# A change to a kernel

A Trainium2 kernel in raw Bass. Each change is traced through the code before it is run; then its result is given, and at the end why.

## The inputs

From the reference program:

~~~python
kernel_name = 'mk_seq_postln_d1_jaxref_r8_3904c6'
_drawn_inputs = setup_inputs
def setup_inputs(seed: int=0):
    np.random.seed(seed)
    _w = jnp.asarray
    def _L0_attn_setup():
        import jax, jax.numpy as jnp
        import numpy as np
        D_MODEL, N_HEADS, BATCH, SEQ = (128, 16, 2, 256)
        def get_freqs(seq, n_dim):
            inv_freq = 1.0 / 10000.0 ** (jnp.arange(0, n_dim, 2, dtype=jnp.float32) / n_dim)
            pos = jnp.arange(seq, dtype=jnp.float32)
            return pos[:, None] * inv_freq[None, :]
        def rope(x, freq):
            cos = jnp.cos(freq)[None, :, None, :]
            sin = jnp.sin(freq)[None, :, None, :]
            x1, x2 = (x[..., ::2], x[..., 1::2])
            r1 = x1 * cos - x2 * sin
            r2 = x1 * sin + x2 * cos
            return jnp.stack([r1, r2], axis=-1).reshape(x.shape)
        key = jax.random.key(seed)
        ks = jax.random.split(key, 5)
        w_scale = 0.01
        return {'x': jax.random.normal(ks[0], (BATCH, SEQ, D_MODEL), dtype=jnp.float32), 'qw': jax.random.normal(ks[1], (D_MODEL, D_MODEL), dtype=jnp.float32) * w_scale, 'kw': jax.random.normal(ks[2], (D_MODEL, D_MODEL), dtype=jnp.float32) * w_scale, 'vw': jax.random.normal(ks[3], (D_MODEL, D_MODEL), dtype=jnp.float32) * w_scale, 'ow': jax.random.normal(ks[4], (D_MODEL, D_MODEL), dtype=jnp.float32) * w_scale}
    _L0_attn_in = _L0_attn_setup()
    def _L0_ffn_setup():
        import jax, jax.numpy as jnp
        import numpy as np
        B, S, D, F, E, K = (4, 256, 128, 512, 4, 2)
        key = jax.random.key(seed)
        k = jax.random.split(key, 6)
        x = jax.random.normal(k[0], (B, S, D), jnp.float32)
        router_w = jax.random.normal(k[1], (D, E), jnp.float32) * D ** (-0.5)
        router_b = jnp.zeros((E,), jnp.float32)
        w1 = jax.random.normal(k[2], (E, D, F), jnp.float32) * 0.02
        w3 = jax.random.normal(k[3], (E, D, F), jnp.float32) * 0.02
        w2 = jax.random.normal(k[4], (E, F, D), jnp.float32) * 0.02
        return {'x': x, 'router_w': router_w, 'router_b': router_b, 'w1': w1, 'w3': w3, 'w2': w2}
    _L0_ffn_in = _L0_ffn_setup()
    _d = {'L0_attn_x': _L0_attn_in['x'], 'L0_attn_qw': _L0_attn_in['qw'], 'L0_attn_kw': _L0_attn_in['kw'], 'L0_attn_vw': _L0_attn_in['vw'], 'L0_attn_ow': _L0_attn_in['ow'], 'L0_ffn_router_w': _L0_ffn_in['router_w'], 'L0_ffn_router_b': _L0_ffn_in['router_b'], 'L0_ffn_w1': _L0_ffn_in['w1'], 'L0_ffn_w3': _L0_ffn_in['w3'], 'L0_ffn_w2': _L0_ffn_in['w2']}
    _x0 = _d['L0_attn_x']
    _d['L0_attn_x'] = jax.random.normal(jax.random.fold_in(jax.random.key(seed), 1), (2, 1024, 128), dtype=_x0.dtype)
    del _x0
    return _d
def setup_inputs(seed=0):
    import zlib
    import numpy as np
    out = dict(_drawn_inputs(seed))
    spreads = {'L0_ffn_router_b': (0.0, 0.8)}
    factors = {'L0_attn_qw': 8.0,
     'L0_attn_kw': 8.0,
     'L0_attn_vw': 8.0,
     'L0_attn_ow': 8.0,
     'L0_ffn_router_w': 8.0,
     'L0_ffn_w1': 6.408,
     'L0_ffn_w3': 6.392,
     'L0_ffn_w2': 6.372}
    for name, (base, spread) in spreads.items():
        noise = np.random.default_rng([zlib.crc32(name.encode()), seed]).standard_normal(out[name].shape)
        drawn = base * np.exp(spread * noise) if base else spread * noise
        out[name] = jnp.asarray(drawn.astype(out[name].dtype))
    for name, factor in factors.items():
        out[name] = (out[name] * factor).astype(out[name].dtype)
    return out
~~~

## The kernel

This version passes the check below. Parts that the changes do not touch are left out, as marked.

~~~python
from contextlib import ExitStack
import numpy as np
import concourse.bass as bass
from concourse import mybir
F32 = mybir.dt.float32
F32R = mybir.dt.float32r
BF16 = mybir.dt.bfloat16
ALU = mybir.AluOpType
ACT = mybir.ActivationFunctionType
AX = mybir.AxisListType
P = 128
B, S, D = 2, 1024, 128
H = 16
DH = D // H
E, F = 4, 512
T = B * S
EPS = 1e-5
GH = 4
QD = P // GH
NG = H // GH
GROUPS = B * NG
CH = 512
NC = S // CH
CHUNKS = T // CH
TI = CH // P
NPR = 2
HR = P // NPR
QB = P // NPR
NB = CH // QB
KT = S // P
# ... lines 31 to 34 left out
KROWS = PRODUCTS * DH
# ... lines 36 to 42 left out
S_UNITS = [(j // NB, prs, j, half) for j in range(S // QB) for half in range(j // NB + 1)
# ... lines 44 to 46 left out
def t_heads(c, kt):
    return 2 if CH - t_off(c, kt) > CH // 2 else GH
T_TILES = [(c, kt) for c in range(NC) for kt in range(TI * (c + 1))]
T_UNITS = [(c, kt, h) for c, kt in T_TILES for h in range(GH // t_heads(c, kt))]
T_END = [sum(u[:2] in T_TILES[:t + 1] for u in T_UNITS) for t in range(len(T_TILES))]
NS = len(S_UNITS)
NT = len(T_UNITS)
SEG_S = [sum(u[0] == c for u in S_UNITS) for c in range(NC)]
SEG_T = [sum(u[0] == c for u in T_UNITS) for c in range(NC)]
NPV = len(T_TILES)
SB = 3
# ... lines 58 to 67 stand in the diff
LATE_AT = [(0, at) for at in (2, 4, 6, 8, 14, 16, 18, 20, 22, 24, 29, 32, 36)] \
    + [(1, at) for at in (2, 4, 6, 8, 10, 12, 14, 16, 18, 21, 24, 27, 30, 33, 36)]
assert len(LATE_AT) == LATE_STEPS * 4
# ... lines 71 to 76 left out
def stage_plan(with_s, with_t):
# ... lines 78 to 82 left out
        return sum(60 + t_heads(c, kt) * (CH - t_off(c, kt)) for (c, kt, _), _ in units)
    plan = []
    done_s = 0
# ... lines 86 to 92 stand in the diff
                plan.append(("T", *T_UNITS[T_AT.index(done_s)], 1))
            if done_s in PV_AT:
                plan.append(("PV", 0, PV_AT.index(done_s), 1))
            plan.append(("S", *unit))
            done_s += 1
            if done_s == SEG_S[0] + 3:
                plan.append(("MROWS", 0))
# ... lines 100 to 104 left out
    for x, ((c, kt, h), ahead) in enumerate(t_units):
        at = T_UNITS.index((c, kt, h)) + NT * ahead
        plan.append(("T", c, kt, h, ahead))
        if not with_s and at in C_AT:
            plan.append(("C", C_AT.index(at)))
        part = min(1, t_work(t_units[S_LATE:x + 1]) / max(1, t_work(t_units[S_LATE:len(t_units) - S_EARLY])))
        while done_s < len(s_units) and s_work(s_units[:done_s + 1]) <= part * s_work(s_units):
            plan.append(("S", *s_units[done_s]))
            done_s += 1
        if with_t and at - lag + 1 in T_END:
            plan += pv(T_END.index(at - lag + 1))
        if with_t and at == MROWS_AT:
            plan.append(("MROWS", NC - 1))
        if with_s and with_t and at == MROWS0_AT:
            plan.append(("MROWS", 0))
    assert done_s == len(s_units)
# ... lines 121 to 125 left out
    plan.append(("END",))
# ... lines 127 to 130 left out
def steady_plan(order, done=0):
    s_units, small = iter(S_UNITS), iter([("MROWS", NC - 1), ("MROWS", 0)])
    t_units = iter([(*u, 0) for u in T_UNITS[T_END[done]:]] + [(*u, 1) for u in T_UNITS[:T_END[0]]])
    tiles, use, plan = iter(T_TILES[done + 1 if done else 0:]), iter(range(len(order))), []
    for letter in order:
        if letter == "s":
            plan.append(("S", *next(s_units)))
# ... lines 138 to 152 left out
STAGES = [PROLOGUE, FIRST] + [STEADY] * (GROUPS - 2) + [LAST]
JOBS = [(s, step) for s, plan in enumerate(STAGES) for step in plan if step[0] in ("S", "MROWS")]
JOB = {x: i for i, x in enumerate(JOBS)}
NJOBS = len(JOBS)
LAST_JOBS = sum(s < GROUPS for s, _ in JOBS)
def last_score(s, c):
    return JOB[s, ("S", *S_UNITS[sum(SEG_S[:c + 1]) - 1])]
PIECE = 3 * E * F // (GROUPS - 2)
# ... lines 161 to 169 left out
def next_steps(n, i):
    r = n - NEXT_AT
    return [(i + 1 + r // UNITS, r % UNITS)] if i + 1 + r // UNITS < CHUNKS else []
assert C_STEPS <= UNITS and EO_STEP + UNITS >= Z_STEP
def transformer_block(nc, x_tok, x_feat, qw, kw, vw, ow, router_w, router_b, w_all,
# ... lines 175 to 177 left out
    with ctx:
        def sb(name, shape, dt=F32):
            return ctx.enter_context(nc.sbuf_tensor(name, shape, dt))
        def sem(name):
            return ctx.enter_context(nc.semaphore(name))
        def ps(name, *banks):
            return ctx.enter_context(nc.psum_tensor(name, [P, *banks, CH], F32))
        low = [ps(f"bank{i}") for i in range(2)]
        t_bank = [ps(f"t_bank{i}", 2) for i in range(TB)]
        o_bank, small_bank = ps("o_bank"), ps("small_bank")
        bank = [*low, *(t[:, i, :] for t in t_bank for i in range(2)), o_bank, small_bank]
        job_bank = [low[0], low[1], small_bank]
        def halves(ch, e):
            parts = 2 if (ch, e) == (CHUNKS - 1, E - 1) else 1
            return [slice(k * CH // parts, (k + 1) * CH // parts) for k in range(parts)]
        def ring(s, step):
            return small_bank if s == GROUPS else job_bank[JOB[s, step] % SB]
# ... lines 195 to 201 stand in the diff
        tri = sb("tri", [P, 2, E * E])
        wqk = sb("wqk", [P, 4, D])
        wv, wo = sb("wv", [P, D]), sb("wo", [P, D])
        rw, rb = sb("rw", [P, E]), sb("rb", [P, E])
        xT = sb("xT", [P, T])
        x_res = sb("x_res", [P, T // P, D])
        w_raw = sb("w_raw", [P, PIECE])
        w_hi, w_lo = sb("w_hi", [P, 3 * E * F], F32R), sb("w_lo", [P, 3 * E * F], F32R)
        by_sb = sb("by_sb", [P, 2, 2, CH])
        by_cos, by_sin = by_sb[:, 0, :, :], by_sb[:, 1, :, :]
        roped = sb("roped", [P, 2, CH])
        q_flat = [sb(f"q_op{u}", [P, NPR * S], F32R) for u in range(2)]
        q_op = [flat[:, :].bitcast(BF16).rearrange("p (c k i q) -> p c k i q", c=NC, i=2, q=QB) for flat in q_flat]
        k_flat = [sb(f"k_op{u}", [P, NPR * S // 2], F32R) for u in range(2)]
        k_op = [flat[:, :].bitcast(BF16).rearrange("p (r t) -> p r t", r=NPR) for flat in k_flat]
        v_op = [sb(f"v_op{u}", [P, KT, GH, QD]) for u in range(2)]
        num = sb("num", [P, PB, GH, CH])
        early = num[:, 0:PB - 1, :, :].rearrange("p i h t -> p (i h t)").bitcast(BF16)\
            .rearrange("p (n r t) -> p n r t", n=2 * CHUNKS, r=PARTS)
# ... lines 221 to 224 left out
        def rope_part(n, r):
            if n < 2 * NC:
                return early[:, n, r, :]
            if r == PARTS - 1:
                return late_third[:, n - PROJ_FIRST, :]
            return late_turn[n - PROJ_FIRST][1].bitcast(BF16)[:, r * CH:(r + 1) * CH]
        maxima = sb("maxima", [P, 2, NPR, S // QB])
# ... lines 232 to 238 stand in the diff
        causal, masked_s = resid, (x1_tw, mg_t, x1_w)
        x1_hi = [q_flat[0][:, ch * CH:(ch + 1) * CH] for ch in range(CHUNKS)]
        x1_lo = [k_flat[ch // 2][:, ch % 2 * CH:(ch % 2 + 1) * CH] for ch in range(CHUNKS)]
        stats, y_stats = (sb(n, [P, TI, 6]) for n in ("stats", "y_stats"))
        mv, y_mv = (sb(n, [P, TI, 2]) for n in ("mv", "y_mv"))
        veps, rstd, y_veps, y_rstd = (sb(n, [P, TI]) for n in ("veps", "rstd", "y_veps", "y_rstd"))
        minus_half = sb("minus_half", [P, TI])
        logits = sb("logits", [P, TI, E])
# ... lines 247 to 253 stand in the diff
        z_sb = num[:, 2, 1, :].rearrange("p (i d) -> p i d", i=TI)
        gate_rows = [turns_sb[:, :, :].rearrange("p n (h t) -> p (n h) t", t=CH), num[:, 3, :, :]]
        ld_v, ld_res, ld_small = (sem(n) for n in ("ld_v", "ld_res", "ld_small"))
        ld_proj = [sem(f"ld_proj_{x}") for x in "qk"]
        ld_tab = [sem(f"ld_tab{c}") for c in range(NC)]
        ld_x = [sem(f"ld_x{ch}") for ch in range(CHUNKS)]
        ld_w = sem("ld_w")
        zeros_stored = sem("zeros_stored")
        ops_filled = sem("ops_filled")
        q_loaded = [[sem(f"q_loaded{u}{c}") for c in range(NC)] for u in range(2)]
        k_loaded = [[sem(f"k_loaded{u}{c}") for c in range(NC)] for u in range(2)]
        v_laid = [sem(f"v_laid{u}") for u in range(2)]
        rot_ready, proj_ready, turned, roped_ready, rest_ready = (sem(n) for n in (
            "rot_ready", "proj_ready", "turned", "roped_ready", "rest_ready"))
        part_ready = [sem(f"part_ready{r}") for r in range(PARTS)]
        late_turned, late_step, late_ready = sem("late_turned"), sem("late_step"), sem("late_ready")
        parts_stored = [[sem(f"parts_stored{i}{x}") for x in "qk"] for i in range(CHUNKS)]
        v_proj, v_cleared, v_copied = (sem(n) for n in ("v_proj", "v_cleared", "v_copied"))
        job_ready, job_read = sem("job_ready"), sem("job_read")
        t_ready, t_exped = sem("t_ready"), sem("t_exped")
        masked, pv_done, o_copied = sem("masked"), sem("pv_done"), sem("o_copied")
        heads_in = [sem(f"heads_in{b}") for b in range(B)]
        max_split, max_joined, split_step, ident_cast = sem("max_split"), sem("max_joined"), sem("split_step"), sem("ident_cast")
        rows_loaded = [sem(f"rows_loaded{c}") for c in range(NC)]
        dve_step = sem("dve_step")
        w_split, w_hi_done, causal_cleared = sem("w_split"), sem("w_hi_done"), sem("causal_cleared")
# ... lines 280 to 287 stand in the diff
        f_w2 = sem("f_w2")
        c_step, f_step = sem("c_step"), sem("f_step")
        f_var, f_rstd, f_z = sem("f_var"), sem("f_rstd"), sem("f_z")
        out_stored = sem("out_stored")
        def load_table(eng, c):
            cols = slice(c * CH, (c + 1) * CH)
            eng.dma_start(cos_sb[:, cols], cos_t[:, cols]).then_inc(ld_tab[c], 16)
            eng.dma_start(sin_sb[:, cols], sin_t[:, cols]).then_inc(ld_tab[c], 16)
        def load_q(eng, n, u, c):
            for h in range(GH):
                pr, i = divmod(h, 2)
                at = (n * GH + h) * DH
                eng.dma_start(q_op[u][i * HR:i * HR + KROWS, c, pr * NB:(pr + 1) * NB, i, :],
                              q_dram[at:at + DH, :, c * CH:(c + 1) * CH].rearrange("d r t -> (d r) t"))\
# ... lines 302 to 305 left out
        def load_k(eng, n, u, c):
            cols = slice(c * CH, (c + 1) * CH)
            by_pair = k_dram[n * GH * DH:(n + 1) * GH * DH, :, cols].rearrange("(p i d) r t -> i (d r) p t", p=NPR, i=2)
            for i in range(2):
                eng.dma_start(k_op[u][i * HR:i * HR + KROWS, :, cols], by_pair[i, :, :, :]).then_inc(k_loaded[u][c], 16)
        block = ctx.enter_context(nc.Block())
# ... lines 312 to 318 stand in the diff
                    load_table(sp, 1)
            sp.sem_inc(out_stored, 16)
            sp.wait_ge(causal_cleared, 1)
            for dst, src in ((ident[:, :], ident_d), (causal[:, CH - QB:CH], mask_d)):
                sp.dma_start(dst, src).then_inc(ld_small, 16)
# ... lines 324 to 326 left out
            def store(n):
                ch, is_k = divmod(n, 2)
                b, c = divmod(ch, NC)
                dram = k_dram if is_k else q_dram
                for part, (first, end, step) in enumerate((Q_AT, K_AT)[is_k]):
                    copies = len(range(first, end, step))
                    if n < PROJ_FIRST:
                        sp.wait_ge(part_ready[part], n + 1)
                    else:
                        sp.wait_ge(late_ready, n - PROJ_FIRST + 1)
# ... lines 337 to 346 left out
            for n in range(2, 2 * NC):
# ... lines 348 to 355 left out
            def send_rows(s, step, to):
                c = step[1]
                sp.wait_ge(job_read, SB + JOB[s, step] + 1)
# ... lines 359 to 366 left out
            for dst, src in ((wo[:, :], ow), (rw[:, :], router_w),
                             (tri[:, :, :], tri_d), (rb[:, :], router_b.partition_broadcast(P))):
                sp.dma_start(dst, src).then_inc(ld_small, 16)
            def gather_heads(n):
                b, g = divmod(n, NG)
                sp.wait_ge(o_copied, 1 + NC * (n + 1))
# ... lines 373 to 379 stand in the diff
                v = 1 - u
# ... lines 381 to 389 stand in the diff
                        if s + 1 == NG:
                            for ch in range(NC, CHUNKS):
                                for stored in parts_stored[ch]:
                                    sp.wait_ge(stored, PARTS * 16)
                        load_q(sp, s + 1, v, 0)
                        if s == 2:
                            for block_n in range(PROJ_FIRST, 2 * CHUNKS):
                                store(block_n)
                    if step == ("T", 1, TI, 0, 0):
                        sp.wait_ge(t_ready, NT * n + T_END[2 * TI - 1])
# ... lines 400 to 420 stand in the diff
                sp.dma_start(out[ch * CH:ch * CH + tiles * P, :].rearrange("(t p) d -> p t d", p=P), z_sb[:, 0:tiles, :])\
# ... lines 422 to 428 stand in the diff
                    continue
                store_out(ch - 1)
            store_out(CHUNKS - 1)
            sp.wait_ge(out_stored, 16 * (CHUNKS + 1) + 16)
        @block.gpsimd
        def _(pool):
# ... lines 435 to 438 left out
            def third_part(n):
                pool.wait_ge(part_ready[1], n + 1)
                pool.tensor_tensor(rope_part(n, 2), roped[:, n % 2, :], rope_part(n, 1),
                                   ALU.subtract).then_inc(part_ready[2], 1)
            def late_block(k):
                n, r = PROJ_FIRST + k // LATE_STEPS, k % LATE_STEPS
                at = n - PROJ_FIRST
                cols = slice(n // 2 % NC * CH, (n // 2 % NC + 1) * CH)
                by_cos, by_sin = late_turn[at]
                if r == 0:
                    pool.wait_ge(late_turned, at + 1)
                    ins = pool.tensor_tensor(by_cos, by_cos, cos_sb[:, cols], ALU.mult)
                if r == 1:
                    ins = pool.tensor_tensor(by_sin, by_sin, sin_sb[:, cols], ALU.mult)
                if r >= 2:
                    pool.wait_ge(late_step, k)
                if k == LATE_STEPS - 1:
                    pool.wait_ge(part_ready[2], PROJ_FIRST)
# ... lines 457 to 471 left out
            def lay_v(g, b, u):
                pool.tensor_copy(v_op[u][:, :, :, 0:DH],
                                 v_tok[:, bass.ds(b * KT, KT), bass.ds(g * GH * DH, GH * DH)]
                                 .rearrange("p k (h d) -> p k h d", h=GH)).then_inc(v_laid[u], 1)
            def split_max(s, c):
# ... lines 477 to 483 left out
                else:
                    pool.wait_ge(job_read, SB + last_score(s, c) + 1)
# ... lines 486 to 492 left out
            def stage(plan, n, u, split=False):
                done = 0
                for step in plan:
                    if step[0] == "S":
# ... lines 497 to 499 left out
                        if (n + 1, done) in LATE_AT:
                            late_block(LATE_AT.index((n + 1, done)))
                    if 0 <= n < GROUPS - 1 and step == ("T", 1, 1, 0, 0):
                        pool.wait_ge(pv_done, PB + NPV * n)
                        lay_v((n + 1) % NG, (n + 1) // NG, u)
# ... lines 505 to 508 left out
                    if step[0] != "T":
                        continue
                    _, c, kt, h, ahead = step
                    if kt >= TI * c and h + 1 == GH // t_heads(c, kt):
                        t = T_TILES.index((c, kt))
# ... lines 514 to 516 left out
                        pool.affine_select(out=tile, in_=tile, compare_op=ALU.is_ge, fill=0.0, base=0,
                                           pattern=[[0, GH], [1, P]], channel_multiplier=-1)\
                            .then_inc(masked, 1)
                    if split and step == ("T", 1, 0, 1, 0):
                        pool.wait_ge(w_hi_done, n)
# ... lines 522 to 529 stand in the diff
            stage(PROLOGUE, -1, 0)
            for n in range(GROUPS - 1):
                stage(STAGES[n + 1], n, 1 - n % 2, split=n > 0)
# ... lines 533 to 536 left out
            def experts(ch, n):
                if 1 <= n <= UNITS and not (ch == CHUNKS - 1 and n == UNITS):
# ... lines 539 to 547 left out
            stage(LAST, GROUPS - 1, 0)
# ... lines 549 to 552 left out
            for i in range(0, CHUNKS - 1):
# ... lines 554 to 558 left out
                        between(*step)
            for n in range(HEAD, Z_STEP + 1):
                experts(CHUNKS - 1, n)
# ... lines 562 to 567 stand in the diff
            for i in (0, 2):
                act.wait_ge(ld_proj[i // 2], 16)
                pair = wqk[:, i, :].rearrange("p (n two) -> p n two", two=2)
                turn = wqk[:, i + 1, :].rearrange("p (n two) -> p n two", two=2)
                act.activation(turn[:, :, 0], pair[:, :, 1], ACT.Copy, scale=-1.0)
                act.activation(turn[:, :, 1], pair[:, :, 0], ACT.Copy).then_inc(rot_ready, 1)
            def copy_v(ch):
                act.wait_ge(v_proj, ch + 1)
                act.activation(v_tok[:, ch * TI:(ch + 1) * TI, :].rearrange("p k d -> p (k d)"),
                               bank[2][:, :], ACT.Copy).then_inc(v_copied, 1)
            def second_part(n):
                act.wait_ge(rest_ready, n + 1)
                act.activation(rope_part(n, 1), roped[:, n % 2, :], ACT.Copy).then_inc(part_ready[1], 1)
            def first_part(n):
                act.wait_ge(roped_ready, n + 1)
                act.activation(rope_part(n, 0), roped[:, n % 2, :], ACT.Copy).then_inc(part_ready[0], 1)
            def copy_turns(n):
                act.wait_ge(proj_ready, n + 1)
                pair, at = 3 + 2 * (n % 2), n - PROJ_FIRST
                act.activation(late_turn[at][0], bank[pair][:, :], ACT.Copy)
                act.activation(late_turn[at][1], bank[pair + 1][:, :], ACT.Copy).then_inc(late_turned, 1)
# ... lines 589 to 600 left out
            act.activation(ident_b[:, :], ident[:, :], ACT.Copy).then_inc(ident_cast, 1)
            copy_turns(5)
            copy_v(3)
            act.wait_ge(roped_ready, PROJ_FIRST)
            copy_turns(6)
            copy_turns(7)
            for ch in range(NC):
# ... lines 608 to 610 left out
            def stage(plan, n, split=False):
                scale = float(DH) ** -0.5
                for step in plan:
                    if split and step == ("T", 1, 0, 0, 0):
                        act.wait_ge(ld_w, n * 16)
                        act.activation(w_hi[:, bass.ds((n - 1) * PIECE, PIECE)], w_raw[:, :], ACT.Copy)\
                            .then_inc(w_hi_done, 1)
                    if step[0] == "T":
                        _, c, kt, h, ahead = step
                        k = NT * (n + ahead) + T_UNITS.index((c, kt, h))
                        t = NPV * ahead + T_TILES.index((c, kt))
# ... lines 622 to 628 left out
                                       .rearrange("p i (k t) -> p i k t", k=each),
                                       ACT.Exp, scale=scale).then_inc(t_exped, 1)
                    if step[0] == "OCOPY":
# ... lines 632 to 640 stand in the diff
                                for stored in parts_stored[NC]:
                                    act.wait_ge(stored, PARTS * 16)
                            act.dma_start(x_res[:, ch * TI:(ch + 1) * TI, :],
# ... lines 644 to 650 left out
            for n in range(-1, GROUPS - 1):
                stage(STAGES[n + 1], n, split=n > 0)
            def between(ch, b, c, r):
                turns = bank[7]
                if r == 7:
                    act.wait_ge(c_x1t, 1 + ch + 1)
                    act.activation(x1_hi[ch], turns[:, :], ACT.Copy).then_inc(c_hi, 1)
                if r == 8:
# ... lines 659 to 661 left out
                    act.activation(x1_tw[:, :], turns[:, :], ACT.Copy).then_inc(c_x1s, 1)
                if r == 12:
                    act.wait_ge(c_top, 1 + ch + 1)
                    act.wait_ge(c_done, ch * 2 + 1)
                    act.activation(gate_w[:, :, :], logits[:, :, :], ACT.Tanh).then_inc(c_tanh, 1)
            def experts_hi(ch, n):
                if 1 <= n <= UNITS:
# ... lines 669 to 671 left out
                    act.activation(hid_hi[:, m % HB, :], hid[:, m % HB, :], ACT.Copy).then_inc(f_hi, 1)
            def experts_silu(ch, n):
                if n < UNITS:
                    act.wait_ge(f_ab, ch * UNITS + n + 1)
                    act.wait_ge(f_hid, ch * UNITS + n + 1)
                    act.activation(silu_sb[:, n % 2, :], bank[2 * (n % 2)][:, :], ACT.Silu).then_inc(f_silu, 1)
            stage(LAST, GROUPS - 1)
            def both(n, i):
                steps = next_steps(n, i)
                for ch, r in steps:
                    if r == 1:
                        between(ch, ch // NC, ch % NC, r)
# ... lines 684 to 700 left out
            act.wait_ge(f_z, 1 + CHUNKS + 1)
# ... lines 702 to 704 left out
        def _(dve):
# ... lines 706 to 713 left out
            dve.sem_inc(job_read, SB)
# ... lines 715 to 720 left out
            for u in range(2):
                dve.memset(v_op[u][:, :, :, DH:2 * DH], 1.0).then_inc(v_cleared, 1)
# ... lines 723 to 726 left out
            def turns_of(n):
                c = n // 2 % NC
                cols = slice(c * CH, (c + 1) * CH)
# ... lines 730 to 735 left out
                dve.tensor_tensor(by_cos[:, n % 2, :], bank[pair][:, :], cos_sb[:, cols], ALU.mult)
                dve.tensor_tensor(by_sin[:, n % 2, :], bank[pair + 1][:, :], sin_sb[:, cols], ALU.mult)\
# ... lines 738 to 744 left out
            def third_part(n):
                dve.wait_ge(part_ready[1], n + 1)
                dve.tensor_tensor(rope_part(n, 2), roped[:, n % 2, :], rope_part(n, 1), ALU.subtract)\
                    .then_inc(part_ready[2], 1)
# ... lines 749 to 753 left out
            third_part(0)
            first_rest(1)
            third_part(1)
            turns_of(2)
            sum_of_turns(2)
# ... lines 759 to 764 stand in the diff
                for step in plan:
                    if step[0] == "S":
                        _, c, prs, j, half = step
                        width = s_width(j, half)
                        if s > 0 and c not in seen:
                            seen.add(c)
                            dve.wait_ge(max_split, NC * (s - 1) + c + 1)
                        job = JOB[s, step]
                        dve.wait_ge(job_ready, job + 1)
                        for i, pr in enumerate(prs):
                            at = slice(i * width, (i + 1) * width)
                            if half == c:
                                if j == 0 and i == 0 and plan is PROLOGUE:
                                    dve.wait_ge(ld_small, 16 * 2)
                                ins = dve.tensor_tensor_reduce(
                                    masked_s[job % SB][:, at], ring(s, step)[:, at], causal[:, CH - width:CH],
                                    1.0, LOWEST, ALU.add, ALU.max, maxima[:, half, pr, j:j + 1])
                            else:
                                ins = dve.tensor_reduce(maxima[:, half, pr, j:j + 1], ring(s, step)[:, at],
                                                        AX.X, ALU.max)
                        ins.then_inc(job_read, 1)
                        done += 1
                        if done == NS:
                            dve.wait_ge(job_read, SB + last_score(s, 1) + 1)
                            dve.tensor_tensor(maxima[:, 0, :, NB:2 * NB], maxima[:, 0, :, NB:2 * NB],
                                              maxima[:, 1, :, NB:2 * NB], ALU.max).then_inc(max_joined, 1)
                    if step[0] == "MROWS":
                        _, c, use = step
                        dve.wait_ge(job_ready, JOB[s, step] + 1)
                        dve.tensor_copy(max_rows[c][:, :], ring(s, step)[0:NPR * PARTS * NB, 0:P]).then_inc(job_read, 1)
# ... lines 795 to 798 left out
            for s in range(GROUPS):
# ... lines 800 to 809 left out
            def normalise(src, dst, done_sem, mv, rstd, tiles=range(TI)):
                for i in tiles:
                    ins = dve.tensor_scalar(dst(i), src(i), mv[:, i, 0:1], rstd[:, i:i + 1], ALU.subtract, ALU.mult)
                ins.then_inc(done_sem, 1)
            def between(ch, r, first=False):
                C_CHAIN = 1 + 2 * TI + 12
                turns = bank[0] if first else bank[7]
                def then(ins, k):
                    ins.then_inc(c_step, 1)
                    dve.wait_ge(c_step, ch * C_CHAIN + k)
                k = 1 + 2 * TI
                if r == 0:
                    b, at = ch // NC, slice(ch * CH, (ch + 1) * CH)
                    dve.wait_ge(heads_in[b], 16 * 2 * GH * NG)
                    dve.wait_ge(c_y, 1 + ch)
                    dve.reciprocal(den_all[:, at], den_all[:, at]).then_inc(c_mg, 1)
                    dve.wait_ge(c_mg, ch + 1)
                    dve.tensor_tensor(mg_t[:, :], o_all[:, at], den_all[:, at], ALU.mult).then_inc(c_mgs, 1)
                if r == 1:
                    dve.wait_ge(c_y, 1 + ch + 1)
                    then(dve.tensor_tensor(resid[:, :], turns[:, :],
                                           x_res[:, bass.ds(ch * TI, TI), :].rearrange("p i d -> p (i d)"), ALU.add), 1)
# ... lines 832 to 867 left out
                if r == 11:
                    then(dve.tensor_scalar(chosen[:, :, :], rank[:, :, :], 1.5, None, ALU.is_lt), k + 9)
                    then(dve.tensor_tensor(logits[:, :, :], logits[:, :, :],
                                           top[:, :].unsqueeze(2).broadcast_to([P, TI, E]), ALU.subtract), k + 10)
                    then(dve.tensor_tensor(gate_w[:, :, :], logits[:, :, :], chosen[:, :, :], ALU.mult), k + 11)
# ... lines 873 to 886 stand in the diff
                    dve.wait_ge(f_lo, ch * UNITS + n + 1)
                    dve.tensor_tensor(hid[:, n % HB, :], bank[2 * (n % 2) + 1][:, :], silu_sb[:, n % 2, :],
                                      ALU.mult).then_inc(f_hid, 1)
                if ch == CHUNKS - 1 and n == UNITS:
# ... lines 891 to 893 left out
                    dve.wait_ge(f_w2, ch * UNITS + m + 1)
                    dve.tensor_tensor(hid_lo[:, m % HB, :], hid[:, m % HB, :], hid_hi[:, m % HB, :].bitcast(F32),
                                      ALU.subtract).then_inc(f_lo, 1)
# ... lines 897 to 904 stand in the diff
                                          ALU.mult).then_inc(f_eo, 1)
                    for k, half in enumerate(halves(ch, e)):
# ... lines 907 to 911 left out
                if n == STAT_STEP:
                    for i in range(TI):
# ... lines 914 to 916 left out
                        dve.bn_stats(y_stats[:, i, :], bank[6 + k][:, i * D:(i + 1) * D]).then_inc(f_step, 1)
                if n == VAR_STEP:
                    variance(f_step, ch * (2 * TI), f_var, y_stats, y_mv, y_veps)
                if n == Z_STEP:
                    dve.wait_ge(out_stored, ch * 16 + 16)
                    dve.wait_ge(f_rstd, ch + 1)
                    for k, half in enumerate(halves(ch, E - 1)):
                        normalise(lambda i: bank[6 + k][:, i * D:(i + 1) * D], lambda i: z_sb[:, i, :], f_z,
                                  y_mv, y_rstd, range(half.start // P, half.stop // P))
            dve.wait_ge(ld_small, 16 * 6)
            dve.wait_ge(ld_res, 16 * CHUNKS)
            stage(LAST, GROUPS)
# ... lines 929 to 932 left out
            for i in range(0, CHUNKS - 1):
# ... lines 934 to 939 left out
            for n in range(HEAD, Z_STEP + 1):
                experts(CHUNKS - 1, n)
        @block.tensor
        def _(pe):
            pe.wait_ge(causal_cleared, 1)
            for width in WARM:
                pe.matmul(o_bank[:, 0:width], causal[:, 0:P], causal[:, 0:width], start=True, stop=True)
            for credit in (c_y, c_log, c_x1t):
                pe.sem_inc(credit, 1)
            def project(n):
                ch, is_k = divmod(n, 2)
                if 2 <= n < PROJ_FIRST + 2:
                    pe.wait_ge(turned, n - 1)
# ... lines 953 to 959 stand in the diff
                    ins = pe.matmul(bank[3 + 2 * (n % 2) + turn][:, :], wqk[:, 2 * is_k + turn, :],
                                    xT[:, ch * CH:(ch + 1) * CH], start=True, stop=True)
                ins.then_inc(proj_ready, 1)
            def project_v(ch):
                if ch == 0:
                    pe.wait_ge(ld_v, 16)
                else:
                    pe.wait_ge(ld_x[ch], 16)
                    pe.wait_ge(v_copied, ch)
                for i in range(TI):
                    ins = pe.matmul(bank[2][:, i * D:(i + 1) * D],
                                    xT[:, ch * CH + i * P:ch * CH + (i + 1) * P], wv[:, :], start=True, stop=True)
                ins.then_inc(v_proj, 1)
            for n in range(3):
                project(n)
            project_v(0)
            project(3)
# ... lines 977 to 982 stand in the diff
                v = 1 - u
                seen = set()
# ... lines 985 to 988 left out
                for step in plan:
                    if step[0] == "S":
                        _, c, prs, j, half = step
                        once(q_loaded[u][c], (16 * GH) + (turn_u - 1) * (16 * (GH + 2)), ("q", c))
                        once(k_loaded[u][half], turn_u * (16 * 2), ("k", half))
                        lo, width = half * CH, s_width(j, half)
                        pe.wait_ge(job_read, JOB[s, step] + 1)
# ... lines 996 to 1000 left out
                    if step[0] == "P":
                        project(step[1])
                    if step[0] == "V":
                        project_v(step[1])
                    if plan is PROLOGUE and step == ("T", 0, 0, 0, 1):
                        pe.wait_ge(v_copied, CHUNKS)
                        pe.wait_ge(late_turned, 2 * CHUNKS - PROJ_FIRST)
                    if step[0] == "T":
                        _, c, kt, h, ahead = step
                        w = u if ahead else v
                        k = NT * (n + ahead) + T_UNITS.index((c, kt, h))
# ... lines 1012 to 1016 left out
                        for pr in range(h, h + each):
                            for i in range(2):
                                rows = slice(i * HR, (i + 1) * HR)
                                ins = pe.matmul(t_bank[k % TB][:, i, (pr - h) * width:(pr - h + 1) * width]
                                                .rearrange("p (j q) -> p j q", q=QB),
                                                k_op[w][rows, pr, kt * P:(kt + 1) * P],
                                                q_op[w][rows, c, pr * NB + off // QB:(pr + 1) * NB, i, :],
                                                start=True, stop=True, tile_position=(i * HR, 0))
                        ins.then_inc(t_ready, 1)
                    if step[0] == "PV":
# ... lines 1027 to 1031 left out
                        if kt == 0:
                            pe.wait_ge(o_copied, 1 + NC * g + c)
                        pe.wait_ge(t_exped, TB + NT * g + T_END[t])
                        if kt >= TI * c:
                            pe.wait_ge(masked, NC * TI * g + kt + 1)
                        for h in range(GH):
                            ins = pe.matmul(o_bank[h * QD:(h + 1) * QD, off:CH], v_op[w][:, kt, h, :],
# ... lines 1039 to 1041 left out
                    if step[0] == "MROWS":
# ... lines 1043 to 1046 left out
                        pe.wait_ge(max_split, NC * g + c + 1)
                        pe.wait_ge(job_read, JOB[s, step] + (SB if s == GROUPS else 1))
# ... lines 1049 to 1056 left out
                            pe.sem_inc(f_w2, HB)
                        experts(0, step[1])
            for s in range(GROUPS):
# ... lines 1060 to 1067 stand in the diff
                                        start=True, stop=True)
                    ins.then_inc(c_y, 1)
                if r == 6:
                    pe.wait_ge(c_x1, 1 + ch + 1)
                    for i in range(TI):
                        ins = pe.transpose(turns[:, i * P:(i + 1) * P], x1_w[:, i * P:(i + 1) * P], ident[:, :])
# ... lines 1074 to 1080 left out
            def experts(ch, n):
                if n < UNITS:
# ... lines 1083 to 1085 left out
                    for w in range(2):
                        at = slice(w * E * F + n * P, w * E * F + (n + 1) * P)
                        for k, (ws, xs) in enumerate(((w_hi, x1_hi), (w_hi, x1_lo), (w_lo, x1_hi))):
                            ins = pe.matmul(bank[2 * (n % 2) + w][:, :], ws[:, at], xs[ch],
                                            start=k == 0, stop=k == 2)
                    ins.then_inc(f_ab, 1)
                if W2_LAG <= n < UNITS + W2_LAG:
# ... lines 1093 to 1097 left out
                    at = slice(2 * E * F + m * P, 2 * E * F + (m + 1) * P)
                    for k, (ws, hs) in enumerate(((w_hi, hid_hi), (w_lo, hid_hi), (w_hi, hid_lo))):
                        if k == 2:
                            pe.wait_ge(f_lo, ch * UNITS + m + 1 + HB)
                        ins = pe.matmul(bank[4 + e % 2][:, :], ws[:, at], hs[:, m % HB, :],
                                        start=f == 0 and k == 0, stop=f == FT - 1 and k == 2)
# ... lines 1104 to 1109 stand in the diff
                            ins = pe.transpose(bank[6 + k][:, i:i + P], sum_t[:, i:i + P], ident[:, :])
                        ins.then_inc(f_tr, 1)
            pe.wait_ge(job_read, SB + LAST_JOBS)
            pe.wait_ge(w_split, 1 + GROUPS - 2)
            pe.wait_ge(ld_small, 16 * 6)
            stage(LAST, GROUPS, 0, 0)
            pe.wait_ge(job_read, SB + NJOBS)
# ... lines 1117 to 1120 left out
            for i in range(0, CHUNKS - 1):
# ... lines 1122 to 1127 left out
            for n in range(HEAD, Z_STEP + 1):
                experts(CHUNKS - 1, n)
def kernel(**inputs):
# ... lines 1131 to 1133 left out
    tokens = x.reshape(T, D)
# ... lines 1135 to 1137 left out
    inv_freq = np.float32(1.0) / np.float32(10000.0) ** (np.arange(0, DH, 2, dtype=np.float32) / np.float32(DH))
    freq = (np.arange(S, dtype=np.float32)[:, None] * inv_freq[None, :]).astype(np.float32)
    row = (np.arange(D) % DH) // 2
    arrays = {
        "x_tok": tokens, "x_feat": np.ascontiguousarray(tokens.T),
# ... lines 1143 to 1145 left out
        "cos_t": np.cos(freq).T[row], "sin_t": np.sin(freq).T[row],
        "ident": np.eye(P, dtype=np.float32),
# ... lines 1148 to 1159 left out
~~~

## The check

Each version is built for the chip and then run in the instruction-level simulator with its race detector on. The run must end, and the outputs must be finite and agree with the reference within bounds. A version can fail by a data race, a semaphore race, a deadlock, NaN or inf, wrong values, a read of memory that it has not written, or a refusal by the build. The simulator fills memory that was never written with NaN and refuses most reads of bytes that still belong to an earlier tile. The race detector takes semaphore waits and drains, with what follows from them, as order. Queue order serves between TensorE's matmuls and transposes, except in the row-tile case below; on another engine it does not order a compute instruction's write after an earlier compute instruction's read, whatever the distance. It also counts as data races, when nothing orders them, two engines on one PSUM bank and 32-partition quadrant, reads included; two matmuls from different row tiles of one tiling mode into one bank and quadrant; and two Pool instructions in which different Q7 cores both read or both write the same 16 partitions, the cores being counted from each operand's start partition. A wait on an engine's compute instruction covers its earlier compute instructions. Most reads of SBUF or PSUM bytes last written under another tensor's name are refused, padding included.

## Change 1, to the kernel above

~~~diff
--- before.py
+++ after.py
@@ -58,10 +58,10 @@
 TB = 2
 HB = 4
 PB = 4
-C_STEPS = 15
+C_STEPS = 16
 C_AT = [2 + 16 * r // 14 for r in range(C_STEPS)]
 PROJ_FIRST = 4
-PROJ_AT = (2, 5, 9)
+PROJ_AT = (5, 9)
 V_AT = 3
 T_AT, PV_AT = (25, 27, 28, 30, 31, 33), (31, 33, 35, 37)
 LATE_STEPS = 7
@@ -86,7 +86,7 @@
     if not with_t:
         for unit in s_units:
             if done_s in PROJ_AT:
-                plan.append(("P", PROJ_FIRST + 1 + PROJ_AT.index(done_s)))
+                plan.append(("P", PROJ_FIRST + 2 + PROJ_AT.index(done_s)))
             if done_s == V_AT:
                 plan.append(("V", CHUNKS - 1))
             if done_s in T_AT:
@@ -195,7 +195,7 @@
         q_dram = nc.dram_tensor("q_scratch", (B * H * DH, PRODUCTS, S), BF16).ap()
         k_dram = nc.dram_tensor("k_scratch", (B * H * DH, PRODUCTS, S), BF16).ap()
         z_dram = nc.dram_tensor("zeros", (PARTS, S), BF16).ap()
-        g_dram = nc.dram_tensor("gate_scratch", (E, T), F32).ap()
+        g_dram = nc.dram_tensor("gate_scratch", (CHUNKS, E, CH), F32).ap()
         turns_sb = sb("turns_sb", [P, 2, S])
         cos_sb, sin_sb = turns_sb[:, 0, :], turns_sb[:, 1, :]
         ident, ident_b = sb("ident", [P, P]), sb("ident_b", [P, P], BF16)
@@ -232,7 +232,7 @@
         neg_max, rest = sb("neg_max", [P, NPR, NB]), sb("rest", [P, NPR, NB])
         max_part = [sb(f"max_part{c}", [P, PARTS, NPR, NB], BF16) for c in range(NC)]
         max_rows = [sb(f"max_rows{c}", [NPR * PARTS * NB, P], BF16) for c in range(NC)]
-        o_sb = sb("o_sb", [P, S])
+        o_sb = [sb(f"o_sb{i}", [P, S]) for i in range(2)]
         o_all, den_all = xT, sb("den_all", [P, T])
         v_tok = sb("v_tok", [P, T // P, D])
         mg_t, x1_w, x1_tw, resid = (sb(n, [P, CH]) for n in ("mg_t", "x1_w", "x1_tw", "resid"))
@@ -247,7 +247,7 @@
         gt, ge = sb("gt", [P, TI, E, E]), sb("ge", [P, TI, E, E])
         rank, chosen = sb("rank", [P, TI, E]), sb("chosen", [P, TI, E])
         top, gate_w, second = sb("top", [P, TI]), sb("gate_w", [P, TI, E]), sb("second", [P, TI])
-        gates = sb("gates", [P, T // P, E])
+        gates, gates_t = sb("gates", [P, E, TI]), sb("gates_t", [E * TI, P])
         hid_hi, hid_lo = q_flat[1][:, :].rearrange("p (n t) -> p n t", n=HB), sb("hid_lo", [P, HB, CH], F32R)
         hid, silu_sb, gated = num[:, 0, :, :], num[:, 1, 0:2, :], num[:, 1, 2:4, :]
         sum_t = num[:, 2, 0, :]
@@ -280,8 +280,8 @@
         c_mg, c_mgs, c_y, c_var, c_rstd, c_x1, c_x1t, c_hi, c_log, c_lo, c_tanh, c_top = (
             sem(n) for n in ("c_mg", "c_mgs", "c_y", "c_var", "c_rstd", "c_x1", "c_x1t",
                              "c_hi", "c_log", "c_lo", "c_tanh", "c_top"))
-        g_stored = sem("g_stored")
-        g_loaded = [sem(f"g_loaded{i}") for i in range(2)]
+        g_turned, g_copied, g_stored = sem("g_turned"), sem("g_copied"), sem("g_stored")
+        g_loaded = [[sem(f"g_loaded{i}{e}") for e in range(E)] for i in range(2)]
         c_done, c_x1s = sem("c_done"), sem("c_x1s")
         f_ab, f_silu, f_hid, f_hi, f_lo, f_eo, f_tr, f_y = (sem(n) for n in (
             "f_ab", "f_silu", "f_hid", "f_hi", "f_lo", "f_eo", "f_tr", "f_y"))
@@ -312,7 +312,8 @@
         @block.sync
         def _(sp):
             sp.dma_start(wqk[:, 0, :], qw).then_inc(ld_proj[0], 16)
-            for ch in range(CHUNKS):
+            sp.dma_start(xT[0:P // 2, 0:CH], x_feat[0:P // 2, 0:CH]).then_inc(ld_x[0], 16)
+            for ch in range(1, CHUNKS):
                 sp.dma_start(xT[:, ch * CH:(ch + 1) * CH], x_feat[:, ch * CH:(ch + 1) * CH]).then_inc(ld_x[ch], 16)
                 if ch == 1:
                     sp.dma_start(wv[:, :], vw).then_inc(ld_v, 16)
@@ -373,7 +374,7 @@
                 for h in range(GH):
                     for k, dst in enumerate((o_all, den_all)):
                         at, rows = g * QD + h * DH, h * QD + k * DH
-                        sp.dma_start(dst[at:at + DH, b * S:(b + 1) * S], o_sb[rows:rows + DH, :])\
+                        sp.dma_start(dst[at:at + DH, b * S:(b + 1) * S], o_sb[n % 2][rows:rows + DH, :])\
                             .then_inc(heads_in[b], 16)
             def stage(plan, s, u, load=False):
                 n = s - 1
@@ -381,9 +382,9 @@
                 for step in plan:
                     if step[0] == "MROWS":
                         send_rows(s, step, u if step[1] == 0 else v)
-                        if step[1] == NC - 1 and n > 0:
+                    if not load:
+                        if step == ("T", 1, TI, 0, 0):
                             gather_heads(n - 1)
-                    if not load:
                         continue
                     if step == ("T", 1, 0, 0, 0):
                         sp.wait_ge(t_ready, NT * n + SEG_T[0])
@@ -400,21 +401,21 @@
                         load_k(sp, s + 1, v, 0)
                         sp.wait_ge(w_split, 1 + n)
                         sp.dma_start(w_raw[:, :], w_all[:, bass.ds(n * PIECE, PIECE)]).then_inc(ld_w, 16)
+                        if n > 0:
+                            gather_heads(n - 1)
                     if step == ("END",):
                         sp.wait_ge(t_ready, NT * n + NT)
                         load_q(sp, s + 1, v, 1)
                         load_k(sp, s + 1, v, 1)
             def spread_gates(ch):
-                cols = slice(ch * CH, (ch + 1) * CH)
-                sp.wait_ge(c_done, 1 + 2 * ch + 2)
+                sp.wait_ge(g_copied, ch + 1)
+                sp.dma_start(g_dram[ch, :, :].rearrange("e (t p) -> (e t) p", p=P), gates_t[:, :]).then_inc(g_stored, 16)
+                sp.wait_ge(g_stored, 16 * (ch + 1))
                 for e in range(E):
-                    sp.dma_start(g_dram[e, cols].rearrange("(t p) -> p t", p=P),
-                                 gates[:, ch * TI:(ch + 1) * TI, e:e + 1].rearrange("p t e -> p (t e)"),
-                                 allow_slow_non_contiguous=True)\
-                        .then_inc(g_stored, 16)
-                sp.wait_ge(g_stored, 16 * E * (ch + 1))
-                sp.dma_start(gate_rows[ch % 2][:, :, :], g_dram[:, cols].partition_broadcast(P))\
-                    .then_inc(g_loaded[ch % 2], 16)
+                    sp.dma_start(gate_rows[ch % 2][:, e, :], g_dram[ch, e, :].partition_broadcast(P))\
+                        .then_inc(g_loaded[ch % 2][e], 16)
+                if ch == 0:
+                    gather_heads(GROUPS - 1)
             def store_out(ch):
                 tiles = TI // 2 if ch == CHUNKS - 1 else TI
                 sp.wait_ge(f_z, 1 + ch + 1)
@@ -422,7 +423,6 @@
                     .then_inc(out_stored, 16)
             for s in range(1, GROUPS + 1):
                 stage(STAGES[s], s, s % 2, load=s < GROUPS - 1)
-            gather_heads(GROUPS - 1)
             for ch in range(0, CHUNKS):
                 spread_gates(ch)
                 if ch == 0:
@@ -522,8 +522,7 @@
                         pool.tensor_tensor(w_lo[:, bass.ds((n - 1) * PIECE, PIECE)], w_raw[:, :],
                                            w_hi[:, bass.ds((n - 1) * PIECE, PIECE)].bitcast(F32), ALU.subtract)\
                             .then_inc(w_split, 1)
-            for n in range(2, PROJ_FIRST):
-                third_part(n)
+            third_part(PROJ_FIRST - 1)
             pool.wait_ge(v_cleared, 4)
             pool.wait_ge(v_copied, NC)
             lay_v(0, 0, 0)
@@ -562,6 +561,7 @@
         @block.scalar
         def _(act):
             act.dma_start(wqk[:, 2, :], kw).then_inc(ld_proj[1], 16)
+            act.dma_start(xT[P // 2:P, 0:CH], x_feat[P // 2:P, 0:CH]).then_inc(ld_x[0], 16)
             load_table(act, 0)
             for credit in (c_hi, o_copied):
                 act.sem_inc(credit, 1)
@@ -632,9 +632,9 @@
                         _, c, ahead = step
                         act.wait_ge(pv_done, PB + NPV * (n + ahead) + (TI if c == 0 else NPV))
                         g = n + ahead
-                        if g > 0 and c == 0:
-                            act.wait_ge(heads_in[(g - 1) // NG], 16 * 2 * GH * ((g - 1) % NG + 1))
-                        act.activation(o_sb[:, c * CH:(c + 1) * CH], o_bank[:, :], ACT.Copy).then_inc(o_copied, 1)
+                        if g > 1 and c == 0:
+                            act.wait_ge(heads_in[(g - 2) // NG], 16 * 2 * GH * ((g - 2) % NG + 1))
+                        act.activation(o_sb[g % 2][:, c * CH:(c + 1) * CH], o_bank[:, :], ACT.Copy).then_inc(o_copied, 1)
                         if RES_FROM <= n < RES_FROM + CHUNKS and c == 0:
                             ch = n - RES_FROM
                             if ch == 0:
@@ -759,6 +759,7 @@
             turns_of(3)
             first_rest(2)
             sum_of_turns(3)
+            third_part(2)
             first_rest(3)
             def stage(plan, s):
                 seen, done = set(), 0
@@ -873,14 +874,18 @@
                     then(dve.tensor_reduce(second[:, :], gate_w[:, :, :], AX.X, ALU.add), k + 12)
                     dve.scalar_tensor_tensor(logits[:, :, :], second[:, :].unsqueeze(2).broadcast_to([P, TI, E]), -0.5,
                                              logits[:, :, :], ALU.mult, ALU.add).then_inc(c_top, 1)
-                if r == C_STEPS - 1:
+                if r == 13:
                     dve.wait_ge(c_tanh, ch + 1)
                     dve.tensor_scalar(gate_w[:, :, :], gate_w[:, :, :], 0.5, 0.5, ALU.mult, ALU.add)\
                         .then_inc(c_done, 1)
                     dve.wait_ge(c_done, 1 + 2 * ch + 1)
-                    dve.tensor_tensor(gates[:, bass.ds(ch * TI, TI), :], gate_w[:, :, :], chosen[:, :, :],
+                    dve.wait_ge(g_turned, ch)
+                    dve.tensor_tensor(gates[:, :, :].rearrange("p e t -> p t e"), gate_w[:, :, :], chosen[:, :, :],
                                       ALU.mult).then_inc(c_done, 1)
-                    dve.wait_ge(c_done, 1 + 2 * ch + 2)
+                if r == 14:
+                    dve.wait_ge(g_turned, ch + 1)
+                    dve.wait_ge(g_stored, 16 * ch)
+                    dve.tensor_copy(gates_t[:, :], bank[7][0:E * TI, 0:P]).then_inc(g_copied, 1)
             def experts(ch, n):
                 if n < UNITS:
                     dve.wait_ge(f_silu, ch * UNITS + n + 1)
@@ -897,8 +902,8 @@
                 if n >= EO_STEP and (n - EO_STEP) % FT == 0 and n < EO_STEP + UNITS:
                     e = (n - EO_STEP) // FT
                     if e == 0:
-                        dve.wait_ge(g_loaded[ch % 2], 16 * (ch // 2 + 1))
                         dve.wait_ge(c_x1s, ch + 1)
+                    dve.wait_ge(g_loaded[ch % 2][e], 16 * (ch // 2 + 1))
                     dve.wait_ge(f_w2, ch * UNITS + FT * (e + 1) + HB)
                     for k, half in enumerate(halves(ch, e)):
                         dve.tensor_tensor(gated[:, e % 2, half], bank[4 + e % 2][:, half], gate_rows[ch % 2][:, e, half],
@@ -953,7 +958,7 @@
                 if n >= PROJ_FIRST + 2:
                     pe.wait_ge(late_turned, n - PROJ_FIRST - 1)
                 if not is_k:
-                    pe.wait_ge(ld_x[ch], 16)
+                    pe.wait_ge(ld_x[ch], 16 if ch else 32)
                 for turn in range(2):
                     if ch == 0:
                         pe.wait_ge(rot_ready if turn else ld_proj[is_k], is_k + 1 if turn else 16)
@@ -977,6 +982,7 @@
             project_v(1)
             project(4)
             project_v(2)
+            project(5)
             pe.sem_inc(pv_done, PB)
             def stage(plan, s, u, turn_u):
                 n = s - 1
@@ -1060,8 +1066,14 @@
                 stage(STAGES[s], s, s % 2, s // 2 + 1)
             def between(ch, r, first=False):
                 turns = bank[0] if first else bank[7]
+                if r == 14:
+                    pe.wait_ge(c_done, 1 + 2 * ch + 2)
+                    pe.wait_ge(job_read, SB + NJOBS)
+                    pe.transpose(bank[7][0:E * TI, 0:P], gates[:, :, :].rearrange("p e t -> p (e t)"), ident[:, :])\
+                        .then_inc(g_turned, 1)
                 if r == 1:
                     pe.wait_ge(c_mgs, ch + 1)
+                    pe.wait_ge(g_copied, ch)
                     pe.wait_ge(c_top, 1 + ch)
                     for i in range(TI):
                         ins = pe.matmul(turns[:, i * D:(i + 1) * D], mg_t[:, i * P:(i + 1) * P], wo[:, :],
@@ -1104,6 +1116,8 @@
                     ins.then_inc(f_w2, 1)
                 if n == TR_STEP:
                     pe.wait_ge(f_z, ch + 1)
+                    if ch == CHUNKS - 1:
+                        pe.wait_ge(g_copied, CHUNKS)
                     for k, half in enumerate(halves(ch, E - 1)):
                         pe.wait_ge(f_y, (ch + 1) * E + k)
                         for i in range(half.start, half.stop, P):
~~~

### Trace

1. The diff, in order.
- `C_STEPS` 15→16, so `C_AT` gains a slot. `PROJ_AT` loses a slot, and its offset becomes +2 (blocks 6, 7).
- `g_dram` becomes (4, 4, 512). `o_sb` becomes two [128, 1024] buffers. `gates` becomes [128, 4, 4], and `gates_t` [16, 128] is new.
- `g_turned` and `g_copied` are new; `g_loaded` is now per slot and expert.
- SP: the x chunk 0 load is split with ACT. `gather_heads` reads `o_sb[n % 2]`, and its calls move. `spread_gates` is rewritten.
- Pool/DVE: `third_part(2)` moves to DVE.
- ACT: half of the x load; `OCOPY` waits for group g-2.
- DVE: gates move to r 13, and a copy of `bank[7]` comes at r 14. `g_loaded` is waited on per expert.
- PE: `ld_x[0]` to 32, an early `project(5)`, a transpose at r 14, waits on `g_copied`.

2. `C_AT`: r=13 gives 2+14=16, r=14 gives 18, r=15 gives 19. Taking the widths as 512, 384, 256, 128 on the diagonal, T units are 6 for c=0 and 14 for c=1, so NT=20 and slot 19 exists. `C_STEPS <= UNITS` is 16 <= 16. Step r=15 has no printed body.

3. Projections. The early block issues 0,1,2,3,4,5 and the prologue 6 and 7, so none is lost. `project(5)` uses banks 5 and 6. It follows `pe.wait_ge(turned, 4)`, which is reached when DVE has consumed block 3 in those banks. The later reader is `copy_turns(5)`, waiting on `proj_ready` 6.

4. `third_part(2)` on DVE: can the third and fourth increments of `part_ready[2]` swap engines? Pool's `third_part(3)` waits for `part_ready[1]` 4. ACT gives that after `rest_ready` 4, from `first_rest(3)`, which stands after `third_part(2)` on DVE. The increments are ordered.

5. x chunk 0: two DMAs of 16 each, on partitions 0–63 and 64–127, then `16 if ch else 32`. The other matmuls on chunk 0 are later on PE. This holds.

6. Transpose at r 14: input [128, 16], output [16, 128] in `bank[7]`, fp32 in and out. In LAST `bank[7]` also holds the MROWS result. `pe.wait_ge(job_read, SB + NJOBS)` needs that row to be issued earlier. The rows of c=1 feed T units from index 6 on, whereas r 14 sits no earlier than unit 18. The value of `MROWS_AT` is left out, but this use puts it early, so no cycle shows.
The next writer of the bank, r 1 of the next chunk, waits `g_copied` ≥ ch. The last chunk's use of bank 7 waits `g_copied` 4.

7. `gates` is rewritten only after `g_turned` ≥ ch. `gates_t` is rewritten only after `g_stored` ≥ 16·ch. SP stores once per chunk after `g_copied` ch+1 and then waits 16·(ch+1), so every count is exact. The DRAM regions of the chunks are disjoint, and each load follows the store's full count.

8. `g_loaded[ch % 2][e]`: 16 for chunks 0 and 1, 32 for 2 and 3, one DMA per use. The row is reused two chunks later behind DVE's r 14 of that chunk. The exact interleaving lines are left out, and the old load had the same position.

9. Gather coverage. Load stages have n=0..5 and gather 0..4. Stage 7 (n=6) gathers 5, LAST (n=7) gathers 6, and `spread_gates(0)` gathers 7. Chunk 2 (b=1) needs gather 7 in `heads_in[1]`. It is issued after `g_copied` 1, which is reached in LAST, so there is no deadlock.

10. `OCOPY` now waits `heads_in[(g - 2) // NG]` at 128·((g-2)%4+1). The old form waited for g-1, and gather g could not be issued until `OCOPY` of g was complete. Then only gathers up to g-1 could have incremented, and the total was exact. With g-2, gather g-1 may already be issued when ACT waits. Can its increments stand in for those of gather g-2, on the same semaphore?

11. Load stages, e.g. g=2: the wait is `heads_in[0]` ≥ 128, from gather 0. Gather 1 is issued in stage n=2 behind `sp.wait_ge(t_ready, NT * n + T_END[2 * TI - 1])`, 14 units into group 2. PE reaches unit 13 only after ACT's exp of about unit 11. If `OCOPY` c=0 stands before that on ACT (its lag is left out), the wait has already passed. That would be the order for load stages.

12. Non-load stages have no such line:
`if not load:` / `if step == ("T", 1, TI, 0, 0):` / `gather_heads(n - 1)`.
Finding the step in SP's Python loop emits no wait. The only wait is inside the gather: `sp.wait_ge(o_copied, 1 + NC * (n + 1))`.
In LAST, n=7, gather 6 waits for `o_copied` ≥ 15, which is one credit plus 14 copies of groups 0 to 6. Copies of group 7 are not included. Before it SP has only the LAST row send, for c=1, which precedes T unit 6.

13. Meanwhile ACT at `OCOPY` g=7, c=0 waits `heads_in[1]` ≥ 16·2·4·2 = 256, meant as gathers 4 and 5. `OCOPY` 6 had waited for 128, at best gather 4. No printed wait before the issue of gather 6 covers the completion of gather 5. So gathers 5 and 6, eight DMAs each, may be in flight together on `heads_in[1]`, and the 256 can be met by a mixture.
The Trainium skill's DMA page states that completion is not FIFO per issuing engine and that two DMAs in flight sharing one semaphore can fill each other's count. Queue order on SP is therefore no remedy.

14. What hangs on it: `o_sb[1]` is read by gather 5 and overwritten by `OCOPY` 7. If the wait is met by increments of gather 6, the overwrite is unordered with the read. Stage 7 has the same shape: gather 5 needs only `o_copied` 13, and `OCOPY` 6 waits `heads_in[1]` ≥ 128 for gather 4. There SP may also pass the row send for c=0 first, whose place is left out. LAST does not depend on it.

15. Space: `o_sb` adds 4 KiB per partition; the total cannot be formed from the printed lines.

16. Weighing: the gate path through PE, DVE and SP closes by counts. The head gathers in the last two stages do not. ACT's wait on `heads_in[1]` can be met by increments of a later gather that nothing orders after it. The unordered reuse of `o_sb` follows from that same ambiguous wait. In simulated time gather 5 probably lands long before, so the values would come out right, but the detector judges order. The forecast is a semaphore race on `heads_in[1]`, with a data race on `o_sb` as the next possibility.

Verdict before the run: it fails with a semaphore race (chance of passing: 17 in 100).

### Result

The version failed with a semaphore race.

~~~text
SemaphoreRace: Activation (I-1561) waits for semaphore $154 heads_in1 >= 256, which can be met by SP (I-370) (incremented it to 144), SP (I-371) (incremented it to 160), SP (I-372) (incremented it to 176), SP (I-373) (incremented it to 192), SP (I-374) (incremented it to 208), SP (I-375) (incremented it to 224), SP (I-376) (incremented it to 240), SP (I-377) (incremented it to 256) and also by SP (I-382) (incremented it to 272), SP (I-383) (incremented it to 288), SP (I-384) (incremented it to 304), SP (I-385) (incremented it to 320), SP (I-386) (incremented it to 336), SP (I-387) (incremented it to 352), SP (I-388) (incremented it to 368), SP (I-389) (incremented it to 384): on hardware the wait may pass after either.
~~~

## Trying a fix

Step 13 found this: SP's I-370 to I-377 (144 to 256) are gather 5, I-382 to I-389 (272 to 384) gather 6. The repair must order each gather after the previous one's completion on its semaphore; one wait inside `gather_heads` serves LAST, stage 7 and the other calls alike.

~~~diff
--- before.py
+++ after.py
@@ -372,4 +372,6 @@
                 b, g = divmod(n, NG)
                 sp.wait_ge(o_copied, 1 + NC * (n + 1))
+                if g > 0:
+                    sp.wait_ge(heads_in[b], 16 * 2 * GH * g)
                 for h in range(GH):
                     for k, dst in enumerate((o_all, den_all)):
~~~

Gather 6 now waits for `heads_in[1]` 256, so its increments follow those that ACT's wait counts; gather 5 likewise waits for 128. SP's own counts are exact, since it alone issues these DMAs in order. The wait needs only DMAs already issued, so it adds no deadlock. `o_sb` reuse becomes ordered too, and no space is added. The remaining risk is a second fault in the new gate path, hidden by the first. Chance of passing: 80 in 100.

The patched version passed the check.

The run confirms that waiting for the previous gather closes the race, and it shows no second fault; the patched version was not run on a chip. The patch cures the fault. It gives up overlap between gathers of one batch, in load stages too, and holds back SP's later DMAs. "The repair must order each gather after the previous one's completion" is too strong: issuing gather 6 after ACT's wait at `OCOPY` 7 would also do.

## Why change 1 failed

The deciding rule is in the message and on the Trainium skill's DMA page: DMAs in flight that share a semaphore can fill each other's count. Among DMA increments, one that a wait does not count is safe only when it is ordered after the wait or after the increments counted.

In the kernel before the change, `OCOPY` g waited for gather g-1, and gather g needs `OCOPY` g, so the increments of gather g came after the wait. With the change, a chip could be harmed: `OCOPY` 7 could overwrite `o_sb[1]` while gather 5 still reads it (not run).

The trace in hindsight. Steps 12 and 13 decided it and hold. The result confirms group 7. Step 14's doubt over `OCOPY` 6 and its 128 is not reported, so left-out row sends likely order it; the wait in `gather_heads` covers it too. The `o_sb` data race that step 14 derived is not reported for the patched version. Step 11 leaned on the left-out lag, step 2 on assumed widths and the left-out `UNITS`, steps 6 and 12 on the unseen `MROWS_AT`. Step 16's remark on simulated time was a guess.

To carry over. When a buffer is doubled and its reuse wait is relaxed by one turn, check whether the next turn's DMAs may already be in flight on the same semaphore. Do so also in the last stages, where the waits of the steady stages fall away.
